# A change to a kernel

A Trainium2 kernel in raw Bass. Each change is traced through the code before it is run; then its result is given, and at the end why.

## The inputs

From the reference program:

~~~python
kernel_name = 'mk_macaron_d2_jaxref_r4_6ea76e'
~~~

The reference program's inputs, by name, type and shape:

~~~text
L0_attn_x: float32 [8, 1024, 256]
L0_attn_w_qkv: float32 [256, 768]
L0_attn_w_out: float32 [256, 256]
L0_attn_b_out: float32 [256]
L0_ffn_Wr: float32 [256, 8]
L0_ffn_br: float32 [8]
L0_ffn_W_up: float32 [4, 256, 682]
L0_ffn_b_up: float32 [4, 682]
L0_ffn_W_down: float32 [8, 682, 256]
L0_ffn_b_down: float32 [8, 256]
L1_attn_ln_gamma: float32 [256]
L1_attn_ln_beta: float32 [256]
L1_attn_in_proj_w: float32 [1024, 256]
L1_attn_conv_w: float32 [512, 1, 4]
L1_attn_conv_b: float32 [512]
L1_attn_x_proj_w: float32 [96, 512]
L1_attn_dt_proj_w: float32 [512, 64]
L1_attn_dt_proj_b: float32 [512]
L1_attn_A_log: float32 [512, 16]
L1_attn_D: float32 [512]
L1_attn_out_proj_w: float32 [256, 512]
L1_ffn_W_r: float32 [256, 256]
L1_ffn_W_k: float32 [256, 256]
L1_ffn_W_v: float32 [256, 256]
L1_ffn_mu_r: float32 [256]
L1_ffn_mu_k: float32 [256]
~~~

## The kernel

This version passes the check below. Parts that the changes do not touch are left out, as marked.

~~~python
import concourse.bass as bass
from concourse import mybir
from contextlib import ExitStack
fp32 = mybir.dt.float32
bf16 = mybir.dt.bfloat16
i32 = mybir.dt.int32
ACT = mybir.ActivationFunctionType
ALU = mybir.AluOpType
AX = mybir.AxisListType
P = 128
B, L, D = 8, 1024, 256
N_TOK = B * L
LT = L // P
# ... lines 14 to 16 left out
EPS = 1e-5
# ... lines 18 to 28 left out
        self.eng, self.sem, self.base, self.n = eng, sem, 0, 0
# ... lines 30 to 48 left out
    def sb(self, name, shape, dt=fp32):
        return self.ctx.enter_context(self.nc.sbuf_tensor(f"{self.stage}_{name}", shape, dt))
    def ps(self, name, shape, dt=fp32):
        return self.ctx.enter_context(self.nc.psum_tensor(f"{self.stage}_{name}", shape, dt))
    def sem(self, name):
        self.all_sems.append(self.nc.alloc_semaphore(f"{self.stage}_{name}"))
        return self.all_sems[-1]
# ... lines 56 to 93 left out
def moe_router(nc, tag, x_in, x_out, xn_dram, Wr, br, consts, logit, fixed, front):
    with ExitStack() as ctx:
        a = Pool_(nc, ctx, tag)
        NX, NO, NN, NPS = 5, 4, 3, 8
        ident = a.sb("ident", [P, P])
        wr = a.sb("wr", [P, DH, E])
        brb = a.sb("brb", [P, E])
        neg_half = a.sb("neg_half", [P, LT])
# ... lines 102 to 105 left out
        mv = [a.sb(f"mv{u}", [P, LT, 2]) for u in range(2)]
        veps = a.sb("veps", [P, LT])
        rstd = [a.sb(f"rstd{u}", [P, LT]) for u in range(2)]
        ps = [a.ps(f"ps{k}", [P, BANK]) for k in range(NPS)]
        ident_loaded, wr_loaded, fills_ready = a.sem("ident_loaded"), a.sem("wr_loaded"), a.sem("fills_ready")
# ... lines 111 to 121 left out
        USES = [(b, "o", k) for b in range(2) for k in range(4)] if front else []
        for b_ in range(B):
# ... lines 124 to 131 left out
        with nc.Block() as block:
# ... lines 133 to 264 left out
            def _(dve):
# ... lines 266 to 271 left out
                def stat(b):
                    if front:
                        summed(b)
                        dve.wait_ge(y_ready, 4 * (b + 1))
                    else:
                        dve.wait_ge(x_loaded[b % NX], x_loads(b))
                    if b:
                        dve.wait_ge(stats_ready, b)
                    for t in range(LT):
                        dve.bn_stats(stats[:, t, :], xt[b % NX][:, t, :]).then_inc(bn_ready, 1)
# ... lines 282 to 318 left out
def moe_choose(nc, tag, xn_dram, logit, slots, ident, same16, below16, pcol, trow):
    with ExitStack() as ctx:
# ... lines 321 to 354 left out
        shifted, exped = a.sem("shifted"), a.sem("exped")
# ... lines 356 to 490 left out
def moe_ffn(nc, tag, x_out, xn_dram, Wup, bup, Wdown, bdown, consts, slots):
# ... lines 492 to 495 left out
    with ExitStack() as ctx:
        a = Pool_(nc, ctx, tag)
        ident = a.sb("ident", [P, P])
# ... lines 499 to 526 left out
        with nc.Block() as block:
# ... lines 528 to 543 left out
            def _(pool):
# ... lines 545 to 556 left out
                def add(n):
# ... lines 558 to 701 left out
def qkv(nc, tag, x_in, qs, ks, vs, Wqkv, consts, group0):
    with ExitStack() as ctx:
        a = Pool_(nc, ctx, tag)
        ident = a.sb("ident", [P, P])
        w = a.sb("w", [P, DH, 3 * D])
        neg_half = a.sb("neg_half", [P, LT])
# ... lines 708 to 712 left out
        mv = [a.sb(f"mv{u}", [P, LT, 2]) for u in range(2)]
        veps = a.sb("veps", [P, LT])
        rstd = [a.sb(f"rstd{u}", [P, LT]) for u in range(2)]
        NPT = 6
        part = [[a.sb(f"part{u}_{k}", [P, BANK], bf16) for k in range(PARTS)] for u in range(NPT)]
        rest = [a.sb(f"rest{u}", [P, BANK]) for u in range(NPT)]
# ... lines 719 to 722 left out
        consts_loaded, fills_ready = a.sem("consts_loaded"), a.sem("fills_ready")
# ... lines 724 to 730 left out
        with nc.Block() as block:
# ... lines 732 to 757 left out
            def _(act):
                def turned(b, k):
                    h, q = k // 2, k % 2
                    if b >= 2 and k == 0:
                        act.wait_ge(v_ready, 4 * (b - 1))
                    act.wait_ge(psT_ready, 4 * b + k + 1)
                    act.copy(xT[b % 2][:, h, q * BANK:(q + 1) * BANK], psT[k % 2][:, :]).then_inc(psT_used, 1)
# ... lines 765 to 801 left out
            def _(pool):
# ... lines 803 to 806 left out
                def rstds(b):
                    pool.wait_ge(stats_ready, b + 1)
                    pool.tensor_scalar(veps[:, :], mv[b % 2][:, :, 1], EPS, None, ALU.add).then_inc(veps_ready, 1)
                    pool.wait_ge(veps_ready, b + 1)
                    pool.tensor_tensor(rstd[b % 2][:, :], veps[:, :], neg_half[:, :], ALU.pow).then_inc(rstd_ready, 1)
# ... lines 812 to 822 left out
            def _(pe):
# ... lines 824 to 835 left out
                for b in range(B):
# ... lines 837 to 848 left out
                    for c in range(LT // 2):
# ... lines 850 to 855 left out
                                                w[:, h, 2 * D:3 * D], start=(h == 0), stop=(h == DH - 1))
# ... lines 857 to 863 stand in the diff
                        if b:
                            dve.wait_ge(stats_ready, b)
                    dve.bn_stats(stats[:, t, :], xt[b % NX][:, t, :]).then_inc(bn_ready, 1)
                def gathered(b):
# ... lines 868 to 870 left out
                    for t in range(LT):
                        ins = dve.bn_aggr(mv[b % 2][:, t, :], stats[:, t, :])
# ... lines 873 to 882 left out
                for b in range(2):
                    for t in range(LT):
                        stat(b, t)
                    gathered(b)
                    normed(b)
                for b in range(B):
                    for c in range(QP):
# ... lines 890 to 893 left out
                        dve.tensor_tensor(rest[n % NPT][:, :], psQ[n % 4][:, :], part[n % NPT][0][:, :],
                                          ALU.subtract).then_inc(rest1, 1)
                        if b + 2 < B:
                            stat(b + 2, c)
                    if b + 2 < B:
# ... lines 899 to 904 stand in the diff
                            ins = dve.tensor_copy(
# ... lines 906 to 1240 left out
def channel_mix(nc, tag, x_in, x_out, WrT, WkT, WvT, mu, consts):
    with ExitStack() as ctx:
        a = Pool_(nc, ctx, tag)
        ident = a.sb("ident", [P, P])
        wr, wk, wv = (a.sb(n, [P, DH, D]) for n in ("wr", "wk", "wv"))
        mus = a.sb("mus", [P, 2, DH])
        omu = a.sb("omu", [P, 2, DH])
        neg_half = a.sb("neg_half", [P, LT])
# ... lines 1249 to 1253 left out
        mv = [a.sb(f"mv{u}", [P, LT, 2]) for u in range(2)]
        veps = a.sb("veps", [P, LT])
        rstd = [a.sb(f"rstd{u}", [P, LT]) for u in range(2)]
        before = a.sb("before", [P, 2, DH, L])
# ... lines 1258 to 1264 left out
        w_loaded, mu_loaded, ident_loaded = a.sem("w_loaded"), a.sem("mu_loaded"), a.sem("ident_loaded")
        omu_ready, zeros_ready = a.sem("omu_ready"), a.sem("zeros_ready")
        x_loaded, xo_stored = a.sems("x_loaded", NX), a.sems("xo_stored")
        bn_ready, stats_ready, veps_ready, rstd_ready = (a.sem(n) for n in ("bn_ready", "stats_ready", "veps_ready", "rstd_ready"))
        xn_ready, t_ready, xT_ready = a.sem("xn_ready"), a.sem("t_ready"), a.sem("xT_ready")
        before_ready, mix_ready = a.sem("before_ready"), a.sem("mix_ready")
# ... lines 1271 to 1279 stand in the diff
            return ps[order_of[(b, kind, k)] % NPS]
        with nc.Block() as block:
# ... lines 1282 to 1295 left out
            def _(pool):
                pool.memset(neg_half[:, :], -0.5).then_inc(zeros_ready, 1)
                for u in range(2):
                    pool.memset(xT[u][:, :, 0:1], 0.0).then_inc(zeros_ready, 1)
                def rstds(b):
                    pool.wait_ge(stats_ready, b + 1)
                    pool.tensor_scalar(veps[:, :], mv[b % 2][:, :, 1], EPS, None, ALU.add).then_inc(veps_ready, 1)
                    pool.wait_ge(veps_ready, b + 1)
                    pool.tensor_tensor(rstd[b % 2][:, :], veps[:, :], neg_half[:, :], ALU.pow).then_inc(rstd_ready, 1)
# ... lines 1305 to 1307 left out
                for b in range(B):
# ... lines 1309 to 1312 left out
                    for c in range(4):
                        pool.wait_ge(y_ready, 4 * b + c + 1)
                        pool.tensor_tensor(xo[b % 2][:, c, :], y[:, c, :],
                                           xt[b % NX][:, 2 * c:2 * c + 2, :].rearrange("p t d -> p (t d)"),
                                           ALU.add).then_inc(xo_ready, 1)
            @block.scalar
            def _(act):
                act.dma_start(ident[:, :], consts["ident"]).then_inc(ident_loaded, 16)
                act.dma_start(mus[:, :, :].rearrange("p a h -> p (a h)"), mu).then_inc(mu_loaded, 16)
# ... lines 1322 to 1324 left out
                def turned(b):
                    if b >= 2:
                        act.wait_ge(mix_ready, 4 * (b - 1))
                    for k in range(2 * DH):
                        h, q = k // 2, k % 2
# ... lines 1330 to 1336 stand in the diff
                        act.wait_ge(mix_ready, 4 * (b - 1) + k + 1)
                    act.activation(before[:, m, h, :], xT[b % 2][:, h, 0:L], ACT.Copy,
                                   scale=omu[:, m, h:h + 1]).then_inc(before_ready, 1)
# ... lines 1340 to 1343 left out
                    act.activation(ka[:, c // 2, (c % 2) * BANK:(c % 2 + 1) * BANK], kr[c][:, :], ACT.Square).then_inc(ka_ready, 1)
                turned(0)
# ... lines 1346 to 1354 stand in the diff
                        if b:
                            act.wait_ge(ka_ready, 4 * (b - 1) + c + 1)
                        act.activation(kr[c][:, :], bank(b, "k", c)[:, :], ACT.Relu).then_inc(kr_ready, 1)
# ... lines 1358 to 1376 stand in the diff
                        dve.wait_ge(stats_ready, b)
                    for t in range(LT):
                        dve.bn_stats(stats[:, t, :], xt[b % NX][:, t, :]).then_inc(bn_ready, 1)
                def gathered(b):
# ... lines 1381 to 1383 left out
                    for t in range(LT):
                        ins = dve.bn_aggr(mv[b % 2][:, t, :], stats[:, t, :])
                    ins.then_inc(stats_ready, 1)
                def normed(b, t):
# ... lines 1388 to 1392 left out
                    dve.tensor_scalar(xn[b % 2][:, t, :], xt[b % NX][:, t, :], mv[b % 2][:, t, 0:1],
                                      rstd[b % 2][:, t:t + 1], ALU.subtract, ALU.mult).then_inc(xn_ready, 1)
                def mixed(b):
# ... lines 1396 to 1416 stand in the diff
                    if b + 1 < B:
                        mixed(b + 1)
                    if b + 3 < B:
                        stat(b + 3)
                        gathered(b + 3)
                    for c in range(4):
# ... lines 1423 to 1426 left out
                        dve.scalar_tensor_tensor(y[:, c, :], bank(b, "v", c)[:, :], 0.5, sg[:, c, :],
                                                 ALU.mult, ALU.mult).then_inc(y_ready, 1)
# ... lines 1429 to 1432 left out
            def _(pe):
                def released(b, kind, k):
                    pe.wait_ge({"k": kr_ready, "t": xT_ready, "r": sg_ready, "v": y_ready}[kind], 4 * b + k + 1)
                def turn(dst, b, k):
                    h, q = k // 2, k % 2
                    pe.wait_ge(xn_ready, LT * b + (LT if h else 4 * q + 4))
                    for j in range(4):
# ... lines 1440 to 1446 stand in the diff
                                        start=(h == 0), stop=(h == DH - 1))
# ... lines 1448 to 1456 left out
                for i, (b, kind, k) in enumerate(USES):
                    dst = ps[i % NPS]
                    if i >= NPS:
                        released(*USES[i - NPS])
                    if kind == "t":
                        turn(dst, b, k)
                    elif kind == "k":
                        if b == 0 and k == 0:
# ... lines 1465 to 1470 stand in the diff
                            pe.wait_ge(ka_ready, 4 * b + 4)
                        by_row(dst, ka, wv, k, v_ready)
DI, NS, TAPS, DTR = 512, 16, 4, 64
IT_ = DI // P
XR = DTR + 2 * NS
EPS2 = 1e-6
DG = 32
NB = P // DG
NQ = NS // NB
UPB = IT_ * NQ * NB
def mamba_inputs(nc, tag, x_in, x_res, dd, dud, bcd, ucd, zsd, w, consts):
    with ExitStack() as ctx:
        a = Pool_(nc, ctx, tag)
        ident = a.sb("ident", [P, P])
# ... lines 1485 to 1495 left out
        neg_half = a.sb("neg_half", [P, LT])
        xt = [a.sb(f"xt{u}", [P, LT, D]) for u in range(NX)]
        xm = [a.sb(f"xm{u}", [P, LT, D]) for u in range(2)]
# ... lines 1499 to 1505 stand in the diff
        cv = [a.sb(f"cv{u}", [P, L]) for u in range(NCV)]
# ... lines 1507 to 1512 left out
        ps = [a.ps(f"ps{k}", [P, L]) for k in range(NPS)]
# ... lines 1514 to 1520 stand in the diff
        c0_ready, c_step, cv_ready, uc_ready = (a.sem(n) for n in ("c0_ready", "c_step", "cv_ready", "uc_ready"))
# ... lines 1522 to 1527 left out
        USES = [(0, "t", 0), (0, "t", 1)]
        for b_ in range(B):
            USES += [(b_, k, j) for k, j in (("u", 0), ("u", 1), ("z", 0), ("u", 2), ("z", 1), ("u", 3), ("z", 2), ("z", 3))]
            USES += [(b_ + 1, "t", 0)] if b_ + 1 < B else []
            USES += [(b_, "xp", 0)]
            USES += [(b_ + 1, "t", 1)] if b_ + 1 < B else []
            USES += [(b_, "dt", j) for j in range(IT_)]
        order_of = {use: i for i, use in enumerate(USES)}
# ... lines 1536 to 1543 left out
        def deltas(eng, b, j):
# ... lines 1545 to 1547 left out
            eng.tensor_tensor(dl[b % 2][j][:, :], pos[j][:, :], dl[b % 2][j][:, :], ALU.add).then_inc(summed(b), 1)
# ... lines 1549 to 1551 left out
            eng.tensor_tensor(du[n % NDU][:, :], dl[b % 2][j][:, :], uc[b % 2][:, j, :], ALU.mult).then_inc(multiplied(b), 1)
        with nc.Block() as block:
            @block.sync
            def _(sp):
# ... lines 1556 to 1575 left out
                for b in range(B):
# ... lines 1577 to 1592 left out
                    for c, lo in ((0, DTR), (BANK, 0)):
                        sp.dma_start(bcd[b][:, c:c + BANK], xd[lo:lo + 2 * NS, c:c + BANK]).then_inc(xd_stored, 16)
# ... lines 1595 to 1605 left out
            @block.gpsimd
            def _(pool):
# ... lines 1608 to 1635 stand in the diff
                    if b:
                        for j in range(IT_):
# ... lines 1638 to 1641 left out
            def _(act):
                def turned(b, h):
                    if b >= 2 and h == 0:
                        act.wait_ge(z_ready, IT_ * (b - 1))
                    act.wait_ge(t_ready, DH * b + h + 1)
                    act.activation(hT[b % 2][:, h, :], ps[place(b, "t", h)][:, :], ACT.Identity,
                                   scale=gamma(h), bias=beta(h)).then_inc(hT_ready, 1)
# ... lines 1649 to 1667 left out
                def x_dbl(b):
# ... lines 1669 to 1672 left out
                    for c, r in ((0, XR), (BANK, P)):
                        act.copy(xd[0:r, c:c + BANK], ps[place(b, "xp", 0)][0:r, c:c + BANK]).then_inc(xd_ready, 1)
# ... lines 1675 to 1722 left out
            def _(dve):
                def stat(b, t):
                    if t == 0:
                        dve.wait_ge(x_loaded[b % NX], 16 * (b // NX + 1))
                        if b:
                            dve.wait_ge(stats_ready, b)
                    dve.bn_stats(stats[:, t, :], xt[b % NX][:, t, :]).then_inc(bn_ready, 1)
# ... lines 1730 to 1742 stand in the diff
                    for t in range(LT):
                        ins = dve.tensor_scalar(xm[b % 2][:, t, :], xt[b % NX][:, t, :], mv[b % 2][:, t, 0:1],
# ... lines 1745 to 1750 stand in the diff
                        ins = dve.tensor_scalar(xr[:, t, :], xt[b % NX][:, t, :], one_r[b % 2][:, t:t + 1],
                                                mr[b % 2][:, t:t + 1], ALU.mult, ALU.subtract)
                    ins.then_inc(xr_ready, 1)
                def convolved(b, j):
                    n = IT_ * b + j
                    dve.wait_ge(c0_ready, n + 1)
                    for i, k in enumerate(range(TAPS - 2, -1, -1)):
                        back = TAPS - 1 - k
                        if i:
                            if b + 2 < B:
                                stat(b + 2, 2 * j + i - 1)
                            dve.wait_ge(c_step, 2 * n + i)
                        ins = dve.scalar_tensor_tensor(cv[n % NCV][:, back:], ps[place(b, "u", j)][:, 0:L - back], tap(j, k),
                                                       cv[n % NCV][:, back:], ALU.mult, ALU.add)
# ... lines 1765 to 1771 left out
                dve.wait_ge(fills_ready, 1)
# ... lines 1773 to 1851 left out
def mamba_scan(nc, tag, dd, dud, bcd, yd, w_alog, consts):
    NC = L // P
    TWICE = 7
# ... lines 1855 to 1857 left out
    with ExitStack() as ctx:
        a = Pool_(nc, ctx, tag)
        gsum = a.sb("gsum", [P, DG])
        ident = a.sb("ident", [P, P])
        aneg = a.sb("aneg", [P, UPB])
        diag = a.sb("diag", [P, NS + TWICE, NC, P])
        bt = [a.sb(f"bt{u}", [P, NC, NS]) for u in range(2)]
        ct = a.sb("ct", [P, NQ, L])
        dlt = [a.sb(f"dlt{v}", [P, NB, L]) for v in range(2)]
        duT = [a.sb(f"duT{v}", [P, NC, P]) for v in range(2)]
# ... lines 1868 to 1872 left out
        psB = [a.ps(f"psB{k}", [P, L]) for k in range(3)]
# ... lines 1874 to 1877 left out
        turned, turn_copied = a.sem("turned"), a.sem("turn_copied")
        diag_ready, diag_begun = a.sem("diag_ready"), a.sem("diag_begun")
# ... lines 1880 to 1883 left out
        def place(n, u):
            return n + NS if u and n < TWICE else n
        def due(n, c):
            if n < TWICE:
                return T_B + 2 + (n * NC + c) * 40 // (TWICE * NC)
            if n < 2 * NB:
# ... lines 1890 to 1895 stand in the diff
        def turn_count(t, last):
# ... lines 1897 to 1910 left out
        with nc.Block() as block:
            @block.sync
            def _(sp):
                sp.dma_start(ident[:, :], consts["ident"]).then_inc(consts_loaded, 16)
                sp.dma_start(du[0:NS, :], bcd[0][0:NS, :]).then_inc(du_loaded, 16)
# ... lines 1916 to 1921 left out
                def weights(b, g):
                    for k in range(NB):
                        n = NS + NB * g + k
                        sp.dma_start(ct[DG * k:DG * (k + 1), g, :],
                                     bcd[b][n:n + 1, :].to_broadcast([DG, L])).then_inc(ct_loaded[g], 16)
# ... lines 1927 to 1929 left out
                def step(b, u, last):
                    for j in range(IT_):
# ... lines 1932 to 1934 left out
                        if rows_first:
                            hold(sp, turned, TURNS * b + 2, passed)
                            sp.dma_start(du[0:NS, :], bcd[b + 1][0:NS, :]).then_inc(du_loaded, 16)
# ... lines 1938 to 1955 left out
            def _(act):
# ... lines 1957 to 1960 left out
                act.sem_inc(ys_ready, YS0)
                act.sem_inc(ys_stored, 16)
                act.wait_ge(a_step, 2)
                def block_(n, c, u):
                    ins = act.activation(diag[:, place(n, u), c, :], ident[:, :], ACT.Copy, scale=bt[u][:, c, n:n + 1])
                    if c == NC - 1:
                        ins.then_inc(diag_ready, 1)
                def out(b, j):
# ... lines 1969 to 1971 left out
                    act.copy(ys[:, :], psY[:, :]).then_inc(ys_ready, 1)
                    hold(act, ys_ready, YS0 + s + 2, passed)
                    act.dma_start(yd[b + 1][j * P:(j + 1) * P, :], ys[:, :]).then_inc(ys_stored, 16)
                def step(b, u, last):
                    slot = {t: (i + 2) % 3 for i, (kind, t) in enumerate(order(last)) if kind == "turn"}
                    for j in range(IT_):
                        act.wait_ge(dlt_loaded[j % 2], 64 * (2 * b + j // 2 + 1))
                        for q in range(SU):
# ... lines 1980 to 1984 left out
                            if t in slot:
                                act.wait_ge(turned, TURNS * b + turn_count(t, last) + 1)
                                if t == 0:
                                    act.copy(bt[1 - u][:, :, :].rearrange("p c n -> p (c n)"),
                                             psB[slot[t]][:, 0:NC * NS]).then_inc(turn_copied, 1)
                                    act.wait_ge(turn_copied, TURNS * b + turn_count(t, last) + 1)
                                else:
                                    act.copy(duT[t % 2][:, :, :].rearrange("p c d -> p (c d)"),
                                             psB[slot[t]][:, :]).then_inc(turn_copied, 1)
# ... lines 1994 to 1997 left out
                            if not last:
                                for i, (n, c) in enumerate(BLOCKS[k]):
                                    if n >= TWICE and i == 0:
                                        act.wait_ge(dB_ready, UPB * b + SU * (IT_ - 1) + NB * (n // NB + 1))
# ... lines 2002 to 2015 stand in the diff
            @block.tensor
            def _(pe):
                pe.wait_ge(consts_loaded, 48)
                pe.sem_inc(summed, SUMMED0)
                def turn_b(s, loads):
                    hold(pe, du_loaded, 16 * loads, passed)
                    for c in range(NC):
                        ins = pe.transpose(psB[s][:, c * NS:(c + 1) * NS], du[0:NS, c * P:(c + 1) * P], ident[0:NS, 0:NS])
                    ins.then_inc(turned, 1)
                def turn_u(s, src):
                    for c in range(NC):
                        ins = pe.transpose(psB[s][:, c * P:(c + 1) * P], src[:, c * P:(c + 1) * P], ident[:, :])
                    ins.then_inc(turned, 1)
                def unit(k, s, u, j):
                    g, r = k % SU // NB, k % NB
# ... lines 2031 to 2036 left out
                def sums(b, G):
                    g = G % NQ
                    pe.wait_ge(weighed, WEIGHED0 + UPB * b + NB * (G + 1))
# ... lines 2040 to 2046 left out
                def step(b, u, last):
                    uses = order(last)
                    before = order(False)
                    for i, (kind, x) in enumerate(uses):
# ... lines 2051 to 2055 left out
                        else:
                            pe.wait_ge(turn_copied, TURNS * b - TURNS * back + turn_count(y, last and not back) + 1)
# ... lines 2058 to 2066 left out
                        if q == 0:
                            pe.wait_ge(turn_copied, TURNS * b + (turn_count(j, last) + 1 if j else 2))
                        if j == 0 and q % NB == 0:
                            pe.wait_ge(diag_ready, NS * b + NB * (q // NB + 1))
                        unit(x, s, u, j)
                        G = (x - LAG_ - NB + 1) // NB
                        if (x - LAG_ - NB + 1) % NB == 0:
                            sums(b if G >= 0 else b - 1, G % (UPB // NB))
# ... lines 2075 to 2078 left out
                for c in range(0, L, BANK):
                    for r in range(NB):
                        pe.matmul(psY[DG * r:DG * (r + 1), c:c + BANK], gsum[:, :], hc[r][:, c:c + BANK], start=True, stop=False)
                sequences(pe, step)
                sums(B - 1, UPB // NB - 1)
            @block.vector
            def _(dve):
# ... lines 2086 to 2094 stand in the diff
                        dve.wait_ge(dA_ready, UPB * b + k + 1)
                        dve.wait_ge(dB_ready, UPB * b + k + 1)
                        s = {x: (i + 2) % 3 for i, (kind, x) in enumerate(order(last)) if kind == "unit"}[k]
                        dve.tensor_tensor_scan(hs[k % 2][:, :], dA[k % 2][:, :], psB[s][:, :], 0.0, ALU.mult,
                                               ALU.add).then_inc(scanned, 1)
                sequences(dve, step)
            @block.gpsimd
            def _(pool):
                for k in range(2 * NB):
                    pool.memset(hc[k][:, :], 0.0).then_inc(weighed, 1)
                pool.wait_ge(weighed, 2 * NB)
                pool.sem_inc(weighed, WEIGHED0 - 2 * NB)
                def step(b, u, last):
                    for k in range(UPB):
# ... lines 2109 to 2111 left out
                        if r == 0:
                            pool.wait_ge(summed, SUMMED0 + BEFORE + UPB // NB * b + k // NB - 1)
                        pool.wait_ge(scanned, SCANNED0 + UPB * b + k + 1)
                        pool.tensor_tensor(hc[NB * (g % 2) + r][:, :], hs[k % 2][:, :], ct[:, g, :], ALU.mult).then_inc(weighed, 1)
                sequences(pool, step)
def mamba_mix(nc, tag, x_res, yd, ucd, zsd, w_outT, d_vec, x_out, WrT, WkT, WvT, mu, consts):
    with ExitStack() as ctx:
        a = Pool_(nc, ctx, tag)
        ident = a.sb("ident", [P, P])
# ... lines 2121 to 2123 left out
        mus = a.sb("mus", [P, 2, DH])
        omu = a.sb("omu", [P, 2, DH])
        neg_half = a.sb("neg_half", [P, LT])
# ... lines 2127 to 2134 left out
        mv = a.sb("mv", [P, LT, 2])
        veps = a.sb("veps", [P, LT])
        rstd = a.sb("rstd", [P, LT])
        before = a.sb("before", [P, 2, DH, L])
# ... lines 2139 to 2145 left out
        w_loaded, mu_loaded, ident_loaded, mix_w_loaded = (a.sem(n) for n in ("w_loaded", "mu_loaded", "ident_loaded", "mix_w_loaded"))
        dv_loaded, omu_ready, fills_ready = a.sem("dv_loaded"), a.sem("omu_ready"), a.sem("fills_ready")
# ... lines 2148 to 2153 left out
        before_ready, mix_ready = a.sem("before_ready"), a.sem("mix_ready")
# ... lines 2155 to 2157 left out
        USES = [(0, kind, k) for kind in "ot" for k in range(4)]
        for b_ in range(B):
# ... lines 2160 to 2168 left out
        with nc.Block() as block:
# ... lines 2170 to 2199 left out
            def _(pool):
                pool.memset(neg_half[:, :], -0.5).then_inc(fills_ready, 1)
                pool.memset(xT[:, :, 0:1], 0.0).then_inc(fills_ready, 1)
                pool.memset(xo[0][:, 0, :], 0.0).then_inc(fills_ready, 1)
                pool.wait_ge(fills_ready, 3)
                def gates(b):
                    for j in range(IT_):
                        pool.wait_ge(zs_loaded[j], 16 * (b + 1))
                        pool.wait_ge(skip_ready, IT_ * b + j + 1)
                        pool.tensor_tensor(g[b % 2][:, j, :], g[b % 2][:, j, :], zs[j][:, :], ALU.mult).then_inc(gated, 1)
                def rstds(b):
                    pool.wait_ge(stats_ready, b + 1)
                    pool.tensor_scalar(veps[:, :], mv[:, :, 1], EPS, None, ALU.add).then_inc(veps_ready, 1)
# ... lines 2213 to 2215 left out
                    pool.tensor_tensor(rstd[:, :], veps[:, :], neg_half[:, :], ALU.pow).then_inc(rstd_ready, 1)
# ... lines 2217 to 2219 left out
                for b in range(B):
# ... lines 2221 to 2226 left out
                    for c in range(4):
                        pool.wait_ge(y_ready, 4 * b + c + 1)
                        pool.tensor_tensor(xo[b % 2][:, c, :], y[:, c, :],
                                           xt[b % NX][:, 2 * c:2 * c + 2, :].rearrange("p t d -> p (t d)"),
                                           ALU.add).then_inc(xo_ready, 1)
            @block.scalar
            def _(act):
                act.dma_start(dv[:, :], d_vec).then_inc(dv_loaded, 16)
                act.dma_start(w[:, :, :], w_outT.rearrange("(h p) e -> p h e", p=P)).then_inc(w_loaded, 16)
                act.dma_start(ident[:, :], consts["ident"]).then_inc(ident_loaded, 16)
                act.dma_start(mus[:, :, :].rearrange("p a h -> p (a h)"), mu).then_inc(mu_loaded, 16)
# ... lines 2238 to 2244 stand in the diff
                    for k in range(2 * DH):
                        h, q = k // 2, k % 2
                        act.wait_ge(t_ready, 4 * b + k + 1)
                        act.copy(xT[:, h, 1 + q * BANK:1 + (q + 1) * BANK], bank(b, "t", k)[:, :]).then_inc(xT_ready, 1)
# ... lines 2249 to 2255 stand in the diff
                    act.wait_ge(kr_ready, 4 * b + c + 1)
                    if b and c == 0:
# ... lines 2258 to 2263 stand in the diff
                        act.wait_ge(k_ready, 4 * b + c + 1)
                        if b:
# ... lines 2266 to 2275 left out
                    if b + 1 < B:
                        turned(b + 1)
# ... lines 2278 to 2285 stand in the diff
                        dve.wait_ge(g_loaded[b % 2][j], 16 * (b // 2 + 1))
                        dve.wait_ge(uc_loaded[j], 16 * (b + 1))
                        dve.scalar_tensor_tensor(g[b % 2][:, j, :], uc[j][:, :], dv[:, j:j + 1], g[b % 2][:, j, :],
                                                 ALU.mult, ALU.add).then_inc(skip_ready, 1)
                def summed(b, k):
# ... lines 2291 to 2296 left out
                    dve.tensor_tensor(x, x, bank(b, "o", k)[:, :], ALU.add).then_inc(sum_ready, 1)
# ... lines 2298 to 2300 left out
                def gathered(b):
# ... lines 2302 to 2305 left out
                    for t in range(LT):
                        ins = dve.bn_aggr(mv[:, t, :], stats[:, t, :])
                    ins.then_inc(stats_ready, 1)
                def normed(b):
# ... lines 2310 to 2312 left out
                        dve.wait_ge(t_ready, 4 * b)
                    for t in range(LT):
# ... lines 2315 to 2327 stand in the diff
                normed(0)
                for k in range(4):
                    mixed(0, k)
# ... lines 2331 to 2334 left out
                for b in range(B):
# ... lines 2336 to 2341 left out
                    for c in range(4):
# ... lines 2343 to 2346 left out
                        dve.scalar_tensor_tensor(y[:, c, :], bank(b, "v", c)[:, :], 0.5, sg[:, c, :],
                                                 ALU.mult, ALU.mult).then_inc(y_ready, 1)
# ... lines 2349 to 2355 left out
            def _(pe):
# ... lines 2357 to 2366 left out
                def turn(dst, b, k):
                    h, q = k // 2, k % 2
                    pe.wait_ge(xn_ready, LT * b + (LT if h else 4 * q + 4))
                    for j in range(4):
# ... lines 2371 to 2377 stand in the diff
                                        start=(h == 0), stop=(h == DH - 1))
                    ins.then_inc(k_ready, 1)
# ... lines 2380 to 2387 left out
                pe.wait_ge(fills_ready, 3)
# ... lines 2389 to 2399 left out
                for i, (b, kind, k) in enumerate(USES):
# ... lines 2401 to 2403 left out
                    if i >= NPS:
                        released(*USES[i - NPS])
                    if kind == "o":
                        outputs(dst, b, k)
                    elif kind == "t":
# ... lines 2409 to 2411 left out
                    elif kind == "k":
                        if b == 0 and k == 0:
# ... lines 2414 to 2419 stand in the diff
                            pe.wait_ge(ka_ready, 4 * b + 4)
                        by_row(dst, ka, wv, k, v_ready)
def constants():
# ... lines 2423 to 2427 left out
    return {
        "ident": np.eye(P, dtype=np.float32),
# ... lines 2430 to 2504 left out
        return nc.dram_tensor(name, a.shape, mybir.dt.from_np(a.dtype), kind="ExternalInput").ap()
# ... lines 2506 to 2511 left out
~~~

## The check

Each version is built for the chip and then run in the instruction-level simulator with its race detector on. The run must end, and the outputs must be finite and agree with the reference within bounds. A version can fail by a data race, a semaphore race, a deadlock, NaN or inf, wrong values, a read of memory that it has not written, or a refusal by the build. The simulator fills memory that was never written with NaN and refuses most reads of bytes that still belong to an earlier tile.

## Change 1, to the kernel above

~~~diff
--- before.py
+++ after.py
@@ -857,7 +857,6 @@
                         ins.then_inc(v_ready, 1)
             @block.vector
             def _(dve):
-                dve.wait_ge(fills_ready, 3)
                 def stat(b, t):
                     if t == 0:
                         dve.wait_ge(x_loaded[b % NX], 16 * (b // NX + 1))
@@ -899,6 +898,8 @@
                         gathered(b + 2)
                     if b >= 2:
                         dve.wait_ge(v_stored[b % 2], 64 * (b // 2))
+                    if b == 0:
+                        dve.wait_ge(fills_ready, 3)
                     for c in range(LT // 2):
                         dve.wait_ge(v_ready, 4 * b + c + 1)
                         for g in range(HG):
@@ -1271,9 +1272,9 @@
         k_ready, kr_ready, ka_ready = a.sem("k_ready"), a.sem("kr_ready"), a.sem("ka_ready")
         r_ready, sg_ready, v_ready, y_ready = a.sem("r_ready"), a.sem("sg_ready"), a.sem("v_ready"), a.sem("y_ready")
         xo_ready = a.sem("xo_ready")
-        USES = [(b, "t", k) for b in range(2) for k in range(4)]
+        USES = [(0, "t", k) for k in range(4)]
         for b_ in range(B):
-            for kind, b in (("k", b_), ("t", b_ + 2), ("r", b_), ("v", b_)):
+            for kind, b in (("k", b_), ("t", b_ + 2), ("r", b_), ("v", b_)) if b_ else (("k", 0), ("t", 1), ("r", 0), ("t", 2), ("v", 0)):
                 USES += [(b, kind, k) for k in range(4) if b < B]
         order_of = {use: i for i, use in enumerate(USES)}
         def bank(b, kind, k):
@@ -1330,7 +1331,7 @@
                         act.wait_ge(t_ready, 4 * b + k + 1)
                         act.copy(xT[b % 2][:, h, 1 + q * BANK:1 + (q + 1) * BANK], bank(b, "t", k)[:, :]).then_inc(xT_ready, 1)
                 def shifted(b, k):
-                    m, h = k // 2, k % 2
+                    m, h = 1 - k // 2, k % 2
                     if k == 0:
                         act.wait_ge(xT_ready, 4 * (b + 1))
                     if b:
@@ -1346,9 +1347,6 @@
                 act.wait_ge(omu_ready, 1)
                 for k in range(4):
                     shifted(0, k)
-                turned(1)
-                for k in range(4):
-                    shifted(1, k)
                 for b in range(B):
                     for c in range(4):
                         act.wait_ge(k_ready, 4 * b + c + 1)
@@ -1358,19 +1356,25 @@
                         if c:
                             squared(b, c - 1)
                     squared(b, 3)
-                    if b + 2 < B:
+                    if b == 0:
+                        turned(1)
+                        for k in range(4):
+                            shifted(1, k)
+                    elif b + 2 < B:
                         turned(b + 2)
                     for c in range(4):
                         act.wait_ge(r_ready, 4 * b + c + 1)
                         if b:
                             act.wait_ge(y_ready, 4 * (b - 1) + c + 1)
                         act.activation(sg[:, c, :], bank(b, "r", c)[:, :], ACT.Sigmoid).then_inc(sg_ready, 1)
-                        if b + 2 < B:
+                        if b and b + 2 < B:
                             shifted(b + 2, c)
+                    if b == 0:
+                        turned(2)
+                        for k in range(4):
+                            shifted(2, k)
             @block.vector
             def _(dve):
-                dve.wait_ge(mu_loaded, 16)
-                dve.tensor_scalar(omu[:, :, :], mus[:, :, :], -1.0, 1.0, ALU.mult, ALU.add).then_inc(omu_ready, 1)
                 def stat(b):
                     dve.wait_ge(x_loaded[b % NX], 16 * (b // NX + 1))
                     if b:
@@ -1396,21 +1400,23 @@
                     if b >= 2:
                         dve.wait_ge(r_ready, 4 * (b - 1))
                     for k in range(4):
-                        m, h = k // 2, k % 2
+                        m, h = 1 - k // 2, k % 2
                         dve.wait_ge(before_ready, 4 * b + k + 1)
                         dve.scalar_tensor_tensor(mix[b % 2][:, m, h, :], xT[b % 2][:, h, 1:1 + L], mus[:, m, h:h + 1],
                                                  before[:, m, h, :], ALU.mult, ALU.add).then_inc(mix_ready, 1)
                 stat(0)
                 gathered(0)
-                stat(1)
+                dve.wait_ge(mu_loaded, 16)
+                dve.tensor_scalar(omu[:, :, :], mus[:, :, :], -1.0, 1.0, ALU.mult, ALU.add).then_inc(omu_ready, 1)
                 for t in range(LT):
                     normed(0, t)
+                stat(1)
                 gathered(1)
+                mixed(0)
                 for t in range(LT):
                     normed(1, t)
                 stat(2)
                 gathered(2)
-                mixed(0)
                 for t in range(LT):
                     normed(2, t)
                 for b in range(B):
@@ -1440,7 +1446,7 @@
                         ins = pe.transpose(dst[:, j * P:(j + 1) * P], xn[b % 2][:, 4 * q + j, h * P:(h + 1) * P], ident[:, :])
                     ins.then_inc(t_ready, 1)
                 def keys(dst, b, c):
-                    pe.wait_ge(mix_ready, 4 * b + 4)
+                    pe.wait_ge(mix_ready, 4 * b + 2)
                     for h in range(DH):
                         ins = pe.matmul(dst[:, :], wk[:, h, (c // 2) * P:(c // 2 + 1) * P],
                                         mix[b % 2][:, 1, h, (c % 2) * BANK:(c % 2 + 1) * BANK],
@@ -1465,6 +1471,8 @@
                             pe.wait_ge(w_loaded, 48)
                         keys(dst, b, k)
                     elif kind == "r":
+                        if k == 0:
+                            pe.wait_ge(mix_ready, 4 * b + 4)
                         by_row(dst, mix[b % 2][:, 0], wr, k, r_ready)
                     else:
                         if k == 0:
@@ -1499,7 +1507,7 @@
         xr = a.sb("xr", [P, LT, D])
         stats = a.sb("stats", [P, LT, 6])
         mv = [a.sb(f"mv{u}", [P, LT, 2]) for u in range(2)]
-        veps, vr, vrr, veps2, r2 = (a.sb(n, [P, LT]) for n in ("veps", "vr", "vrr", "veps2", "r2"))
+        veps, veps2 = a.sb("veps", [P, LT]), a.sb("veps2", [P, LT])
         r1 = a.sb("r1", [P, LT])
         r12, one_r, mr = ([a.sb(f"{n}{u}", [P, LT]) for u in range(2)] for n in ("r12", "one_r", "mr"))
         hT = [a.sb(f"hT{u}", [P, DH, L]) for u in range(2)]
@@ -1514,7 +1522,7 @@
         consts_loaded, fills_ready = a.sem("consts_loaded"), a.sem("fills_ready")
         x_loaded, xr_stored = a.sems("x_loaded", NX), a.sem("xr_stored")
         bn_ready, stats_ready, p_step, scales_ready = (a.sem(n) for n in ("bn_ready", "stats_ready", "p_step", "scales_ready"))
-        r2_ready = a.sem("r2_ready")
+        r12_ready, r1_ready = a.sem("r12_ready"), a.sem("r1_ready")
         xm_ready, xr_ready = a.sem("xm_ready"), a.sem("xr_ready")
         t_ready, hT_ready = a.sem("t_ready"), a.sem("hT_ready")
         u_ready, z_ready, xp_ready, dt_ready = (a.sem(n) for n in ("u_ready", "z_ready", "xp_ready", "dt_ready"))
@@ -1608,28 +1616,23 @@
                 pool.memset(neg_half[:, :], -0.5).then_inc(fills_ready, 1)
                 pool.wait_ge(fills_ready, 1)
                 def scales(b):
-                    m, v, n = mv[b % 2][:, :, 0], mv[b % 2][:, :, 1], 5 * b
+                    m, v = mv[b % 2][:, :, 0], mv[b % 2][:, :, 1]
                     pool.wait_ge(stats_ready, b + 1)
                     if b >= 2:
                         pool.wait_ge(xm_ready, b - 1)
                         pool.wait_ge(xr_ready, b - 1)
                     if b:
-                        pool.wait_ge(scales_ready, 3 * b)
+                        pool.wait_ge(r12_ready, b)
+                        pool.wait_ge(scales_ready, 2 * b)
+                    pool.tensor_scalar(veps2[:, :], v, 1.0 + EPS2, EPS * EPS2, ALU.mult, ALU.add).then_inc(p_step, 1)
+                    pool.wait_ge(p_step, 2 * b + 1)
+                    pool.tensor_tensor(r12[b % 2][:, :], veps2[:, :], neg_half[:, :], ALU.pow).then_inc(r12_ready, 1)
                     pool.tensor_scalar(veps[:, :], v, EPS, None, ALU.add).then_inc(p_step, 1)
-                    pool.wait_ge(p_step, n + 1)
-                    pool.tensor_tensor(r1[:, :], veps[:, :], neg_half[:, :], ALU.pow).then_inc(p_step, 1)
-                    pool.wait_ge(p_step, n + 2)
-                    pool.tensor_tensor(vr[:, :], v, r1[:, :], ALU.mult).then_inc(p_step, 1)
+                    pool.wait_ge(p_step, 2 * b + 2)
+                    pool.tensor_tensor(r1[:, :], veps[:, :], neg_half[:, :], ALU.pow).then_inc(r1_ready, 1)
+                    pool.wait_ge(r1_ready, b + 1)
                     pool.tensor_scalar(one_r[b % 2][:, :], r1[:, :], 1.0, None, ALU.add).then_inc(scales_ready, 1)
-                    pool.wait_ge(p_step, n + 3)
-                    pool.tensor_tensor(vrr[:, :], vr[:, :], r1[:, :], ALU.mult).then_inc(p_step, 1)
                     pool.tensor_tensor(mr[b % 2][:, :], m, r1[:, :], ALU.mult).then_inc(scales_ready, 1)
-                    pool.wait_ge(p_step, n + 4)
-                    pool.tensor_scalar(veps2[:, :], vrr[:, :], EPS2, None, ALU.add).then_inc(p_step, 1)
-                    pool.wait_ge(p_step, n + 5)
-                    pool.tensor_tensor(r2[:, :], veps2[:, :], neg_half[:, :], ALU.pow).then_inc(r2_ready, 1)
-                    pool.wait_ge(r2_ready, b + 1)
-                    pool.tensor_tensor(r12[b % 2][:, :], r1[:, :], r2[:, :], ALU.mult).then_inc(scales_ready, 1)
                 scales(0)
                 scales(1)
                 for b in range(B):
@@ -1730,13 +1733,13 @@
                 def gathered(b):
                     dve.wait_ge(bn_ready, LT * (b + 1))
                     if b >= 2:
-                        dve.wait_ge(scales_ready, 3 * (b - 1))
+                        dve.wait_ge(scales_ready, 2 * (b - 1))
                         dve.wait_ge(xm_ready, b - 1)
                     for t in range(LT):
                         ins = dve.bn_aggr(mv[b % 2][:, t, :], stats[:, t, :])
                     ins.then_inc(stats_ready, 1)
                 def normed(b):
-                    dve.wait_ge(scales_ready, 3 * (b + 1))
+                    dve.wait_ge(r12_ready, b + 1)
                     dve.wait_ge(stats_ready, b + 1)
                     if b >= 2:
                         dve.wait_ge(t_ready, DH * (b - 1))
@@ -1745,6 +1748,7 @@
                                                 r12[b % 2][:, t:t + 1], ALU.subtract, ALU.mult)
                     ins.then_inc(xm_ready, 1)
                 def residual(b):
+                    dve.wait_ge(scales_ready, 2 * (b + 1))
                     if b:
                         dve.wait_ge(xr_stored, 16 * b)
                     for t in range(LT):
@@ -1890,6 +1894,7 @@
                 return 56 + c // 4
             return 60 + ((n - 2 * NB) * NC + c) // 5
         BLOCKS = [[(n, c) for n in range(NS) for c in range(NC) if due(n, c) == k] for k in range(2 * UPB)]
+        BY_ACT = 2
         MADE_FIRST = [(n, c) for n in range(NS) for c in range(NC) if due(n, c) < UPB]
         TURN_AT = {T_B: 0, **{SU * j + T_U: j + 1 for j in range(IT_)}}
         TURNS = len(TURN_AT)
@@ -2002,14 +2007,14 @@
                                     block_(n, c, 1 - u)
                 act.wait_ge(turned, 1)
                 act.copy(bt[0][:, :, :].rearrange("p c n -> p (c n)"), psB[0][:, 0:NC * NS]).then_inc(turn_copied, 1)
+                act.wait_ge(turned, 2)
+                act.copy(duT[0][:, :, :].rearrange("p c d -> p (c d)"), psB[1][:, :]).then_inc(turn_copied, 1)
                 act.wait_ge(turn_copied, 1)
                 for n, c in MADE_FIRST:
-                    if n < NB:
+                    if n < BY_ACT:
                         block_(n, c, 0)
-                act.wait_ge(turned, 2)
-                act.copy(duT[0][:, :, :].rearrange("p c d -> p (c d)"), psB[1][:, :]).then_inc(turn_copied, 1)
-                act.wait_ge(diag_begun, sum(n >= NB for n, c in MADE_FIRST))
-                act.sem_inc(diag_ready, sum(n >= NB and c == NC - 1 for n, c in MADE_FIRST))
+                act.wait_ge(diag_begun, NB - BY_ACT)
+                act.sem_inc(diag_ready, sum(n >= BY_ACT and c == NC - 1 for n, c in MADE_FIRST))
                 sequences(act, step)
                 out(B - 1, IT_ - 1)
                 act.wait_ge(ys_stored, 16 * (IT_ * B + 2))
@@ -2086,9 +2091,12 @@
                 dve.sem_inc(scanned, SCANNED0)
                 dve.wait_ge(turn_copied, 1)
                 dve.wait_ge(consts_loaded, 48)
-                for n, c in MADE_FIRST:
-                    if n >= NB:
-                        dve.tensor_scalar(diag[:, n, c, :], ident[:, :], bt[0][:, c, n:n + 1], None, ALU.mult).then_inc(diag_begun, 1)
+                rest = [(n, [c for m, c in MADE_FIRST if m == n]) for n in range(BY_ACT, NS)]
+                rest = [(n, len(cs)) for n, cs in rest if cs]
+                for n, m in rest:
+                    dve.tensor_tensor(diag[:, n, 0:m, :], ident[:, :].rearrange("p (o d) -> p o d", o=1).to_broadcast([P, m, P]),
+                                      bt[0][:, 0:m, n:n + 1].to_broadcast([P, m, P]), ALU.mult).then_inc(diag_begun, 1)
+                dve.wait_ge(diag_begun, len(rest))
                 def step(b, u, last):
                     for k in range(UPB):
                         dve.wait_ge(weighed, WEIGHED0 + UPB * b + k - 1)
@@ -2238,7 +2246,6 @@
                 for d_, s_ in ((wk, WkT), (wr, WrT), (wv, WvT)):
                     act.dma_start(d_[:, :, :], s_.rearrange("(h p) d -> p h d", p=P)).then_inc(mix_w_loaded, 16)
                 act.wait_ge(fills_ready, 3)
-                act.wait_ge(omu_ready, 1)
                 def turned(b):
                     if b:
                         act.wait_ge(mix_ready, 4 * b)
@@ -2249,7 +2256,7 @@
                 def shifted(b):
                     act.wait_ge(xT_ready, 4 * (b + 1))
                     for k in range(4):
-                        m, h = k // 2, k % 2
+                        m, h = 1 - k // 2, k % 2
                         act.activation(before[:, m, h, :], xT[:, h, 0:L], ACT.Copy,
                                        scale=omu[:, m, h:h + 1]).then_inc(before_ready, 1)
                 def squared(b, c):
@@ -2258,6 +2265,7 @@
                         act.wait_ge(v_ready, 4 * b)
                     act.activation(ka[:, c // 2, (c % 2) * BANK:(c % 2 + 1) * BANK], kr[c][:, :], ACT.Square).then_inc(ka_ready, 1)
                 turned(0)
+                act.wait_ge(omu_ready, 1)
                 shifted(0)
                 for b in range(B):
                     for c in range(4):
@@ -2278,8 +2286,6 @@
                         shifted(b + 1)
             @block.vector
             def _(dve):
-                dve.wait_ge(mu_loaded, 16)
-                dve.tensor_scalar(omu[:, :, :], mus[:, :, :], -1.0, 1.0, ALU.mult, ALU.add).then_inc(omu_ready, 1)
                 dve.wait_ge(dv_loaded, 16)
                 def skips(b):
                     for j in range(IT_):
@@ -2315,13 +2321,15 @@
                         dve.tensor_scalar(xn[:, t, :], xt[b % NX][:, t, :], mv[:, t, 0:1],
                                           rstd[:, t:t + 1], ALU.subtract, ALU.mult).then_inc(xn_ready, 1)
                 def mixed(b, k):
-                    m, h = k // 2, k % 2
+                    m, h = 1 - k // 2, k % 2
                     if b and k == 0:
                         dve.wait_ge(r_ready, 4 * b)
                     dve.wait_ge(before_ready, 4 * b + k + 1)
                     dve.scalar_tensor_tensor(mix[:, m, h, :], xT[:, h, 1:1 + L], mus[:, m, h:h + 1],
                                              before[:, m, h, :], ALU.mult, ALU.add).then_inc(mix_ready, 1)
                 skips(0)
+                dve.wait_ge(mu_loaded, 16)
+                dve.tensor_scalar(omu[:, :, :], mus[:, :, :], -1.0, 1.0, ALU.mult, ALU.add).then_inc(omu_ready, 1)
                 for k in range(4):
                     summed(0, k)
                 gathered(0)
@@ -2371,7 +2379,7 @@
                         ins = pe.transpose(dst[:, j * P:(j + 1) * P], xn[:, 4 * q + j, h * P:(h + 1) * P], ident[:, :])
                     ins.then_inc(t_ready, 1)
                 def keys(dst, b, c):
-                    pe.wait_ge(mix_ready, 4 * b + 4)
+                    pe.wait_ge(mix_ready, 4 * b + 2)
                     for h in range(DH):
                         ins = pe.matmul(dst[:, :], wk[:, h, (c // 2) * P:(c // 2 + 1) * P],
                                         mix[:, 1, h, (c % 2) * BANK:(c % 2 + 1) * BANK],
@@ -2414,6 +2422,8 @@
                             pe.wait_ge(mix_w_loaded, 48)
                         keys(dst, b, k)
                     elif kind == "r":
+                        if k == 0:
+                            pe.wait_ge(mix_ready, 4 * b + 4)
                         by_row(dst, mix[:, 0], wr, k, r_ready)
                     else:
                         if k == 0:
~~~

### Trace

1. Hunks, in order.
 - qkv DVE: `fills_ready, 3` wait moves from the top to just before the first V copies.
 - channel_mix: `USES` reordered for b=0. `m = 1 - k // 2` in `shifted` and `mixed`. ACT: `turned(1)`, `shifted(1)` move into trip 0, and `turned(2)`, `shifted(2)` move to its end. DVE: `omu` and `stat(1)` later, `mixed(0)` earlier. PE: `keys` waits 4b+2, and "r" gains a 4b+4 wait.
 - mamba_inputs: `vr`, `vrr`, `r2` go; `r12` comes from one pow; new `r12_ready` and `r1_ready`; `scales_ready` is 2 per batch.
 - mamba_scan: `BY_ACT = 2`; duT copy before the ACT diag blocks; the DVE makes diag with broadcast `tensor_tensor`; `diag_begun` counts change.
 - mamba_mix: `omu` moves after `skips(0)`, ACT's `omu_ready` wait after `turned(0)`, plus the same m flip and `mix_ready` split.

2. qkv. Does the DVE touch a filled buffer before the new wait? The printed `stat` reads xt, `rest` is written from psQ and part, and `pool.tensor_tensor(rstd...neg_half)` is Pool's own. The V copies follow `if b == 0: dve.wait_ge(fills_ready, 3)`, and b=1 comes later on that queue. The order is preserved there. The body of `normed` is left out.

3. channel_mix, counts. `USES` is now t0 at 0-3, k0 4-7, t1 8-11, r0 12-15, t2 16-19, v0 20-23, k1 24-27, t3 28-31. `NPS` is not printed; take 8. t1 needs xT_ready 1-4, r0 needs kr_ready 1-4, t2 needs xT_ready 5-8, v0 needs sg_ready 1-4, k1 needs xT_ready 9-12, t3 needs y_ready 1-4. ACT produces in the order xT 1-4, kr 1-4, xT 5-8, sg 1-4, xT 9-12, which matches.

4. Can the three engines wait in a circle in trip 0?
 - DVE runs normed(0), stat(1), gathered(1), mixed(0). mixed(0) needs before_ready 1-4, hence ACT `turned(0)`, hence t_ready 1-4, hence normed(0), which came earlier. `omu` precedes normed(0), so ACT's `omu_ready` wait is met.
 - k0 needs mix_ready 2. t1 needs normed(1), next on the DVE. ACT `shifted(1)` needs mix_ready 1-4, from mixed(0).
 - r0 needs mix_ready 4. t2 needs normed(2), which the DVE runs before its loop.
 - ACT `turned(2)` needs mix_ready 4. `shifted(2)` needs mix_ready 5-8, from mixed(1), the DVE's first act in trip 0, which needs only before_ready 5-8 from `shifted(1)`.
 - v0 needs ka_ready 4, and y(0) follows. No cycle appears. Trip 1 has k1, `turned(3)` with mix_ready 8, then `shifted(3, c)` with mix_ready 9-12 from mixed(2), whose r_ready 4 is already met. The last trips skip `turned` and `shifted` because b+2 is not below B.

5. Does the flip of m break the half-tile waits? k=0,1 now write mix[1] and k=2,3 write mix[0]. `keys` reads `mix[b % 2][:, 1, h, ...]` for both h after 4b+2, and "r" reads mix[0] after 4b+4. `shifted` and `mixed` use the same k order, so `before` reuse through 4(b-1)+k+1 names the same slice. Overwriting mix waits r_ready 4(b-1), and the keys come ahead of r on PE, where the Trainium skill (TensorE page) says matmuls complete in program order.

6. mamba_inputs, value. Old: r1·r2 = [(v+e)(v/(v+e)+e2)]^-1/2 = [v(1+e2)+e·e2]^-1/2. New: `1.0 + EPS2` and `EPS * EPS2`, the same expression. `EPS2` is a module global.

7. mamba_inputs, semaphores. p_step is 2 per batch: veps2 gives 2b+1, veps gives 2b+2. b=0: waits 1, 2. b=1: waits 3, 4. b=7: 15, 16. `veps2` reuse waits r12_ready b; `veps` and `r1` reuse waits scales_ready 2b; r12 reuse waits xm_ready b-1; one_r and mr wait xr_ready b-1. `gathered(b)` rewrites mv[b%2] after scales_ready 2(b-1), meaning batches 0 to b-2 whole; Pool's reads of v precede those through waited p_step values. `normed` waits r12_ready; `residual`, which reads one_r and mr, got its own `scales_ready, 2 * (b + 1)`. Every removed tile has lost its printed readers.

8. mamba_scan, which blocks. UPB = 64, NC = 8, NS = 16. n=7 is due 56-57. For n≥8, 60+x//5 < 64 gives x < 20: n=8 and 9 whole, n=10 with c 0-3. T_B is not printed; n 0-6 are taken whole. `rest` is n=2..9 with m=8 and n=10 with m=4, 9 entries. `0:m` is right since due grows with c. Operands are [P,m,P] fp32 in SBUF, all starting at partition 0, with stride-0 inputs: legal for the DVE.

9. Count of diag_ready in batch 0: ACT 2 (n=0,1), `sem_inc` 8 (n=2..9), later ACT 6 (n=10..15): 16, as `NS * b` expects.

10. ACT waits only `diag_begun` 2, then credits n=2..9. Can PE read diag 4 too soon? n=2,3 are done by that count, so q=0..3 is covered on the DVE side. The psB slots are `(i + 2) % 3`, so use 3 reuses unit 0's slot and needs that scan. The DVE scans only after `dve.wait_ge(diag_begun, len(rest))`, 9. If turns do not fall among the first uses, unit 4 stands behind all DVE diag writes, as does n=10's lower half. The `scanned` wait line on PE is left out; the printed turn branch shows its counterpart.

11. Can the credit of 8 satisfy PE's `diag_ready` 4 before ACT's n=0,1 finish? Formerly PE's `turn_copied` 2 lay behind those activations; the duT copy now precedes them, so that cover is gone. The credit follows them on ACT's in-order queue. The PSUM page warns that an increment on a sequencer-only nop may fire early. The printed lines do not show which class `sem_inc` is. The earlier version already had one wait of 4 facing 4 activation increments and a credit of 6 with no wait for those activations between, and met the race check; that suggests, without proving, that the credit counts as ordered behind ACT's work. This stays the main doubt.

12. mamba_scan deadlock: the DVE needs turn_copied 1 and constants, ACT needs diag_begun 2 and turned 2, and PE's turns need only loads. No loop.

13. mamba_mix. `skips(0)` needs loads only; `omu` follows `mu_loaded`; ACT's `shifted(0)` stands after `omu_ready`. `turned(b)` waits mix_ready 4b, and `mixed(b, 0)` waits r_ready 4b. `keys` at 4b+2 and "r" at 4b+4 match the flipped m.

14. Weighing: counts, values and orders close in four stages. The riskiest access is PE reading diag 0 and 1 on a credit from ACT; the closing line is `act.sem_inc(diag_ready, ...)` behind the activations on the same queue. A pass is forecast, with a data race there as the alternative.

Verdict before the run: it passes the check (chance of passing: 73 in 100).

### Result

The version read memory that it had not written, or went out of bounds.

~~~text
RuntimeError: Attempt to read data for sbuf tensor s2_diag (id: 325) accessed memory that's potentially conflicting with
  - s1_w_in (line 50, 
~~~

## Trying a fix

Step 11 found it: the cut message shows a read of `s2_diag` in bytes still `s1_w_in`'s. ACT's credit of 8 alone meets PE's first `diag_ready` 4, likely before blocks n=0,1 land. ACT must wait for its own two counts; the duT copy can stay early.

~~~diff
--- before.py
+++ after.py
@@ -2014,4 +2014,5 @@
                     if n < BY_ACT:
                         block_(n, c, 0)
+                act.wait_ge(diag_ready, BY_ACT)
                 act.wait_ge(diag_begun, NB - BY_ACT)
                 act.sem_inc(diag_ready, sum(n >= BY_ACT and c == NC - 1 for n, c in MADE_FIRST))
~~~

Before the credit `diag_ready` can only hold ACT's two increments, for n=0 and n=1 at c=7, so the wait for 2 puts the credit behind both completions. The activations need nothing that the credit releases, so no loop arises, and the total stays 16. Units from n=4 on still lean on unit 0's scan through the slot reuse, whose wait is left out. A later stage may hide a second fault. A pass is the likelier end. Chance of passing: 79 in 100.

The patched version passed the check.

The pass bears out the missing wait in the simulator (the patched version was not run on a chip). The patch cures the fault and keeps the early duT copy and `BY_ACT = 2`. It gives up only ACT's running ahead of its own two blocks. One place to firm up is the credit for n=4 to 9 after `diag_begun` 2, which the forecast rests on a left-out `scanned` wait. No run tested any hunk alone.

## Why change 1 failed

The deciding rule is the Trainium skill's PSUM page: semaphore operations run on the sequencer, which waits only for dispatch of prior instructions, not for completion. Before the change PE's `turn_copied` wait for 2 covered blocks n=0 and 1, because the duT copy stood after them on ACT's FIFO. By that rule a chip could read stale bytes there too (not run).

The trace in hindsight. Step 11 found the place and the lost cover, then let it go. It said "The printed lines do not show which class `sem_inc` is", yet the PSUM page lists "sem ops" among the sequencer-only instructions. It also argued that the earlier version's pass suggested the credit is ordered behind ACT's work. That pass was explained by `turn_copied` 2, the very cover the same step had just declared gone.

Step 14 then named `act.sem_inc(diag_ready, ...)` "behind the activations on the same queue" as the closing line, treating issue order as completion order. The one wait between the activations and the credit was on `diag_begun`, a count that the DVE raises. The trace did rank this access as the riskiest, but it should have forecast a failure there instead of a pass. The counts in steps 8 and 9 hold, given step 8's assumption about the unprinted `T_B`.

To carry over. When work around a bare `sem_inc` is reordered, find the wait or explicit drain that proves the earlier engine instructions complete; queue position does not. If a moved instruction's increment had been that proof, either the credit now needs a wait or an explicit drain for that work before it, or the reader that it releases needs another wait for that work.
